# A change to a kernel

A Trainium2 kernel in raw Bass. Each change is traced through the code before it is run; then its result is given, and at the end why.

## The inputs

From the reference program:

~~~python
kernel_name = 'mk_seq_preln_d2_jaxref_r8_13ab1d'
~~~

The reference program's inputs, by name, type and shape:

~~~text
L0_attn_q: float32 [4, 256, 512]
L0_attn_w_qkv: float32 [6144, 512]
L0_attn_w_dense: float32 [512, 4096]
L0_ffn_A: float32 [64, 16, 512]
L0_ffn_B: float32 [64, 512, 16]
L0_ffn_Wr: float32 [64, 512]
L1_attn_Wq: float32 [4096, 512]
L1_attn_Wk: float32 [1024, 512]
L1_attn_Wv: float32 [1024, 512]
L1_attn_Wo: float32 [512, 4096]
L1_attn_q_norm_w: float32 [128]
L1_attn_k_norm_w: float32 [128]
L1_ffn_gate_q: int32 [1792, 512]
L1_ffn_gate_absmax: float32 [14336]
L1_ffn_up_q: int32 [1792, 512]
L1_ffn_up_absmax: float32 [14336]
L1_ffn_down_q: int32 [512, 1792]
L1_ffn_down_absmax: float32 [14336]
~~~

## The kernel

This version passes the check below. Parts that the changes do not touch are left out, as marked.

~~~python
import numpy as np
import concourse.bass as bass
from concourse import mybir
from contextlib import ExitStack
F32 = mybir.dt.float32
F32R = mybir.dt.float32r
I32 = mybir.dt.int32
ALU = mybir.AluOpType
ACT = mybir.ActivationFunctionType
AX = mybir.AxisListType
P = 128
BATCH, SEQ, D = 4, 256, 512
TOK = BATCH * SEQ
NT = TOK // P
DC = D // P
HALF = 512
GROUPS, HEADS = 8, 4
HD = 128
EXPERTS, RANK, TOPK = 64, 16, 16
ER = EXPERTS * RANK
EC = ER // P
FF = 1792
MT = FF // P
# ... lines 24 to 30 left out
EARLY = 2 * MT
# ... lines 32 to 41 left out
        up = down = np.float32(v)
        yield up
        for _ in range(count):
# ... lines 45 to 47 left out
    lines = []
# ... lines 49 to 66 left out
def slot_steps(b, rms):
    if rms:
        half, ahead = (0 if b in (1, 2) else 1), (0 if b == 0 else 1)
        tiles = [K, Q0, Q1] if b in (1, 3) else [Q2, Q3, V]
    else:
        half, ahead = (1, 0) if b in (0, 1) else (0, 1)
        tiles = [K, Q0, Q1] if b in (0, 2) else [Q2, Q3, V]
    t = [("tile", x, half, ahead) for x in tiles]
    roots = rms and b in (1, 3)
# ... lines 76 to 95 left out
def first_slot_steps(rms):
    softmax = [[("scores", 0), ("mask", 0), ("max", 0, 0)], [("max", 1, 0), ("exp", 0), ("normalise", 0)], [("exp", 1)]]
    if rms:
        s = [("q_rms", 1, 0), ("tile", Q2, 1, 0)] + softmax[0] + [("w_next", K)] + softmax[1] + [("tile", Q3, 1, 0)]
        s += [("w_next", Q0)] + softmax[2] + [("tile", V, 1, 0), ("normalise", 1), ("q_rms", 1, 1), ("w_next", Q1)]
        return s + [("v_turn", 1)] + [("w_next", X) for X in (Q2, Q3, V)] + [("transpose",)]
    s = softmax[0] + softmax[1][0:1] + [("tile", K, 1, 0)] + softmax[1][1:] + softmax[2] + [("tile", Q0, 1, 0)]
# ... lines 103 to 122 stand in the diff
def lead_steps(rms):
    if rms:
        s = [("norm_stats", [3]), ("tile", K, 0, 0), ("norm_root", [3], "dve"), ("norm_write", 3, "dve")]
        s += [("tile", Q0, 0, 0), ("tile", V, 0, 0), ("k_rms", 0), ("tile", Q1, 0, 0), ("v_turn", 0)]
        s += [("q_rms", 0, 0), ("tile", Q2, 0, 0), ("tile", Q3, 0, 0), ("norm_turn", 3), ("q_rms", 0, 1)]
        s += [("q_rms_turn", 0), ("tile", K, 1, 0), ("roots", 0), ("tile", Q0, 1, 0), ("k_rms", 1)]
        return s + [("tile", Q1, 1, 0), ("k_norm", 0)]
    s = [("norm_stats", list(range(BATCH))), ("norm_root", list(range(BATCH)), "all")]
    s += [("lead_write", "dve", [0, 1, 2]), ("lead_write", "act", [3]), ("lead_turn", [0, 1, 2, 3])]
    s += [("lead_write", "dve", [4, 5]), ("lead_write", "act", [6, 7]), ("warm",), ("tile", K, 0, 0)]
    s += [("lead_turn", [4, 5]), ("tile", Q0, 0, 0), ("lead_turn", [6, 7])]
# ... lines 134 to 145 stand in the diff
SIDE = 2
class Tally:
    def __init__(self):
        self.turns, self.n = 0, 0
    def up(self, by=1):
        self.n += by
    def value(self):
        return self.turns + self.n
# ... lines 154 to 159 left out
        before = self.last[bank]
# ... lines 161 to 167 left out
        for t, by in grows:
            t.turns = i * by
        body(i)
    for (t, by), n in zip(grows, starts):
# ... lines 172 to 175 left out
def build(nc, x_in, w_attn, w_dense, lora_a, lora_wr, lora_b, norm_w, codes, absmax, kept, out):
    with ExitStack() as ctx:
        def sem(name):
            return ctx.enter_context(nc.semaphore(name))
# ... lines 180 to 184 left out
        xt_hi = sb("xt_hi", [P, DC, TOK], F32R)
        xt_lo = sb("xt_lo", [P, DC, TOK], F32R)
# ... lines 187 to 204 left out
        s_ring_free = sem("s_ring_free")
        s_xn = sem("s_xn")
# ... lines 207 to 211 left out
        s_scores = sem("s_scores")
# ... lines 213 to 232 left out
        def mm3(o, l_hi, l_lo, r_hi, r_lo, start=True, stop=True):
            nc.tensor.matmul(o, l_lo, r_hi, start=start, stop=False)
            nc.tensor.matmul(o, l_hi, r_lo, start=False, stop=False)
            return nc.tensor.matmul(o, l_hi, r_hi, start=False, stop=stop)
        def as_f32(ap):
            return ap.bitcast(F32)
        pe_ring, act_ring, dve_ring, pool_ring = Ring(), Ring(), Ring(), Tally()
        ring_banks = [ring[:, 0, :], ring[:, 1, :], turned[:, 2, :, :].rearrange("p a b -> p (a b)")]
        act_hi, dve_hi, dve_chain, pool_chain = Tally(), Tally(), Tally(), Tally()
# ... lines 242 to 253 left out
        def roots(eng, link, y, v, tmp):
# ... lines 255 to 264 left out
        def pe_ring_bank(pe, side=False):
            bank, before = pe_ring.take(side)
            if not isinstance(pe_ring.turns, int) or before > 0:
                pe.wait_ge(s_ring_free, pe_ring.turns + before)
# ... lines 269 to 271 left out
        def act_ring_tile(act, side=False):
            bank, _ = act_ring.take(side)
            act.wait_ge(s_ring_full, act_ring.value())
# ... lines 275 to 278 left out
        def dve_ring_tile(dve, after_hi=False, side=False):
            bank, _ = dve_ring.take(side)
            if after_hi:
                dve_hi.up()
                dve.wait_ge(s_ring_hi, dve_hi.value())
            else:
                dve.wait_ge(s_ring_full, dve_ring.value())
            return ring_banks[bank]
        def dve_ring_free(ins):
# ... lines 288 to 293 stand in the diff
            for t in tiles:
                if dve_normed.n < NT:
                    dve.wait_ge(s_x[t], 16)
                elif t == tiles[0]:
                    dve.wait_ge(s_ring_free, dve_ring.value())
# ... lines 299 to 302 left out
                st = nc.vector.bn_aggr(mv[:, t, :], bn[:, t, :])
            st.then_inc(s_var, 1)
        def norm_root(eng, link, batches):
# ... lines 306 to 318 stand in the diff
                dve_vars.up()
            elif step[0] == "norm_root" and step[2] in ("dve", "all"):
                dve.wait_ge(s_var, dve_vars.value())
                norm_root(nc.vector, dve_link, step[1])
                if step[2] == "all":
                    tiles = slice(2 * step[1][0], 2 * step[1][-1] + 2)
                    nc.vector.scalar_tensor_tensor(shift[:, tiles], mv[:, tiles, 0], -1.0, rstd[:, tiles], ALU.mult,
                                                   ALU.mult).then_inc(s_shift, 1)
            elif step[0] == "norm_write" and step[2] == "dve":
                dve_norm_write(step[1])
            elif step[0] == "norm_turn":
                dve_norm_turn(dve, step[1])
        def pool_norm(pool, step):
            if step[0] == "norm_stats":
                pool_vars.up()
            elif step[0] == "norm_root" and step[2] == "pool":
                pool.wait_ge(s_var, pool_vars.value())
                norm_root(nc.gpsimd, pool_link, step[1])
                tiles = slice(2 * step[1][0], 2 * step[1][-1] + 2)
                pool_link(nc.gpsimd.tensor_tensor(shift[:, tiles], mv[:, tiles, 0], rstd[:, tiles], ALU.mult))
                nc.gpsimd.tensor_scalar(shift[:, tiles], shift[:, tiles], -1.0, 0.0, ALU.mult,
                                        ALU.add).then_inc(s_shift, 1)
            elif step[0] == "norm_turn":
                pool_ring.up(2)
# ... lines 343 to 350 stand in the diff
                pe_ring_done(ins)
            xt_at[b] = pe_ring.n
        def act_norm(act, step):
            if step[0] == "norm_root" and step[2] in ("pool", "all"):
                act_shifts.up()
            elif step[0] == "norm_write" and step[2] == "act":
                act.wait_ge(s_shift, act_shifts.value())
                act.wait_ge(s_ring_free, act_ring.value())
                for t in (2 * step[1], 2 * step[1] + 1):
                    nc.scalar.activation(xn[:, t % 2, :], x[:, t, :], ACT.Identity, bias=shift[:, t:t + 1],
                                         scale=rstd[:, t:t + 1]).then_inc(s_xn, 1)
            elif step[0] == "norm_turn":
                act_norm_turn(act, step[1])
        xt_at = [0] * BATCH
# ... lines 365 to 369 left out
        def dve_norm_turn(dve, b):
            for t in range(2 * b, 2 * b + 2):
                tile = dve_ring_tile(dve, after_hi=True)
                at = slice(t * P, (t + 1) * P)
# ... lines 374 to 391 left out
        s_deq = sem("s_dequantised")
        s_kept = sem("s_kept")
        lines = nf4_lines()
        def dequant_buffers(scope, name):
            lv = sb(f"lv_{name}", [P, 8, D], F32, scope)
            deq = sb(f"deq_{name}", [P, 2, D], F32, scope)
            return lv, deq
        def code_buffers(scope, name):
            code = sb(f"code_{name}", [P, 2, D], F32, scope)
            am = sb(f"absmax_{name}", [P, 2, D], F32, scope)
# ... lines 402 to 407 left out
        def pool_centre(pool, count, par, code):
            pool.wait_ge(s_codes[par], 48 * count)
            hold(nc.gpsimd)
            nc.gpsimd.tensor_scalar(code[:, par, :], code[:, par, :].bitcast(I32), -7.0, 1.0, ALU.add,
                                    ALU.mult).then_inc(s_centred, 1)
        def act_lines(act, j, par, half, code, lv):
            if half == 0:
                act.wait_ge(s_centred, j + 1)
            for q in range(4 * half, 4 * half + 4):
                scale, offset = lines[q]
                ins = nc.scalar.activation(lv[:, q, :], code[:, par, :], ACT.Copy, bias=offset, scale=scale)
            ins.then_inc(s_lines, 1)
        def dve_top(dve, j, half, lv):
            at = 4 * half
            dve.wait_ge(s_lines, 2 * j + half + 1)
            dve_link(nc.vector.scalar_tensor_tensor(lv[:, at:at + 2, :], lv[:, at:at + 2, :], 0.0,
                                                    lv[:, at + 2:at + 4, :], ALU.max, ALU.max))
            nc.vector.tensor_tensor(lv[:, at, :], lv[:, at, :], lv[:, at + 1, :], ALU.max).then_inc(s_tops, 1)
        def pool_value(pool, j, par, lv, deq, am):
            pool.wait_ge(s_tops, 2 * j + 2)
            hold(nc.gpsimd)
            pool_link(nc.gpsimd.tensor_tensor(deq[:, par, :], lv[:, 0, :], lv[:, 4, :], ALU.subtract))
            nc.gpsimd.tensor_tensor(deq[:, par, :], deq[:, par, :], am[:, par, :], ALU.mult).then_inc(s_deq, 1)
        RING_TURN = [2 * WT + 2 + 2 * BATCH, 2 * WT + 2 + 2 * BATCH + 2 + 4 + 2 + 2]
        def split_steps(pool, dst_hi, dst_lo, src, sem_done):
            hold(nc.gpsimd)
# ... lines 434 to 440 stand in the diff
            S0 = 32 * layer
            qt_hi = sb(f"qt_hi{layer}", [P, HEADS, TOK], F32R, scope)
            qt_lo = sb(f"qt_lo{layer}", [P, HEADS, TOK], F32R, scope)
            qt_f = sb(f"qt_f{layer}", [P, HEADS, BATCH, P], F32, scope)
# ... lines 445 to 450 left out
            p1 = sb(f"p1{layer}", [P, HEADS, SEQ], F32, scope)
# ... lines 452 to 454 left out
            ot_lo = sb(f"ot_lo{layer}", [P, 2, HEADS, P], F32R, scope)
            negmax = sb(f"negmax{layer}", [P, 2, HEADS], F32, scope)
            bias = sb(f"bias{layer}", [P, 2, HEADS], F32, scope)
# ... lines 458 to 463 stand in the diff
                k_raw = sb("k_raw", [P, 2, HALF], F32, scope)
                sumsq = xn
                ms = sb("ms", [P, HALF // P, ROWS], F32, scope)
                ms_tmp = sb("ms_tmp", [P, HALF // P, ROWS], F32, scope)
# ... lines 468 to 470 left out
            if not rms:
                lv, deq = dequant_buffers(scope, "early")
                code, am = code_buffers(scope, "early")
# ... lines 474 to 484 left out
            def pe_lead(pe, step):
                if step[0] == "lead_turn":
                    for t in step[1]:
# ... lines 488 to 491 left out
                        for c in range(DC):
                            at = slice(c * P, (c + 1) * P)
# ... lines 494 to 520 left out
            def pe_steps(pe, steps, g, b):
                n = None if b is None else S0 + 4 * g + b
                pe_ring.last = [pe_ring.n] * 3
                for step in steps:
# ... lines 525 to 593 left out
                    elif step[0] == "q_rms":
                        _, half, pair = step
# ... lines 596 to 618 left out
                    elif step[0] == "k_norm":
                        tile = pe_ring_bank(pe, side=True)
                        pe_roots.up()
                        pe.wait_ge(s_roots, pe_roots.value())
# ... lines 623 to 627 left out
                    elif step[0] == "transpose":
# ... lines 629 to 633 left out
                        for k in range(2):
                            if k == 1:
                                pe.wait_ge(s_ring_free, pe_ring.turns + pe_ring.last[SIDE])
                            for h in range(HEADS):
                                ins = nc.tensor.transpose(turned[:, 1 + k, h, :],
                                                          p1[:, h, k * P:(k + 1) * P], ident[:, :])
                            ins.then_inc(s_turned, 1)
            def act_steps(act, steps, g, b):
                n = None if b is None else S0 + 4 * g + b
# ... lines 643 to 648 stand in the diff
                        for j in range(3):
                            act.wait_ge(s_turned, 3 * (n - 1) + j + 1)
                            nc.scalar.copy(pt_hi[:, j, :, :], turned[:, j, :, :]).then_inc(s_pt_hi, 1)
                    elif step[0] in NORM_STEPS:
# ... lines 653 to 662 left out
                    elif step[0] == "pv":
                        for k in range(2):
                            act.wait_ge(s_pv, 2 * (n - 1) + k + 1)
                            nc.scalar.copy(ot_hi[:, k, :, :], turned[:, k, :, :]).then_inc(s_ot_hi, 1)
                    elif step[0] == "tile":
                        _, X, half, ahead = step
                        tile = act_ring_tile(act)
                        tile_b = tile.rearrange("p (b s) -> p b s", b=2)
                        cols = slice(half * HALF, (half + 1) * HALF)
                        if X == V:
                            continue
                        if rms:
                            if not isinstance(act_sq.value(), int) or act_sq.value() > 0:
                                act.wait_ge(s_sq_split, act_sq.value())
# ... lines 677 to 695 left out
                    elif step[0] == "ffn_hi":
                        act.wait_ge(s_ring_full, last_slots[1])
                        ffn_hi(act, step[1])
            def dve_steps(dve, steps, g, b):
                n = None if b is None else S0 + 4 * g + b
# ... lines 701 to 706 stand in the diff
                        for j in range(3):
                            dve.wait_ge(s_pt_hi, 3 * (n - 1) + j + 1)
                            nc.vector.tensor_tensor(pt_lo[:, j, :, :], turned[:, j, :, :],
                                                    as_f32(pt_hi[:, j, :, :]), ALU.subtract).then_inc(s_pt_lo, 1)
                    elif step[0] in NORM_STEPS:
                        dve_norm(dve, step)
                    elif step[0] == "mask":
                        of = b + step[1]
                        dve.wait_ge(s_scores, n + step[1] + 1)
# ... lines 716 to 757 left out
                    elif step[0] == "tile":
# ... lines 759 to 769 left out
                        else:
# ... lines 771 to 773 left out
                            hi, lo = (kt_hi[:, cols], kt_lo[:, cols]) if X == K else \
                                (qt_hi[:, X - Q0, cols], qt_lo[:, X - Q0, cols])
                            dve_ring_free(nc.vector.tensor_tensor(lo, tile, as_f32(hi), ALU.subtract))
                    elif step[0] == "v_turn":
                        tile = dve_ring_tile(dve, after_hi=True, side=True)
                        at = slice(4 * step[1], 4 * step[1] + 4)
# ... lines 780 to 795 left out
                    elif step[0] == "roots":
                        half = step[1]
                        dve.wait_ge(s_ring_free, dve_ring.turns + dve_ms[0])
# ... lines 799 to 804 left out
                        nc.vector.tensor_tensor(q_slope[:, half, :, :], ms[:, :, 0:HEADS],
                                                of_group.unsqueeze(1).to_broadcast([P, HALF // P, HEADS]),
                                                ALU.mult).then_inc(s_roots, 1)
                        dve.wait_ge(s_roots, dve_roots.value())
# ... lines 809 to 818 left out
            def pool_steps(pool, steps, g, b, refill=True, final=False):
                if b is not None:
                    squares_used[0] = pool_ring.n
                if b is None and rms:
                    pool_roots.up()
# ... lines 824 to 829 stand in the diff
                        pool_norm(pool, step)
                    if step[0] in ("k_rms", "q_rms"):
                        squares_used[0] = pool_ring.n
                    if step[0] == "tile":
                        _, X, half, ahead = step
                        if rms and X != V:
                            pool_sq.up()
                            part = half if X == K else (half + 1 + X - Q0) % 2
                            pool.wait_ge(s_sq, pool_sq.value())
# ... lines 839 to 841 left out
                        if half == 1 and refill and not held(b, X):
                            pool.wait_ge(s_ring_full, pool_ring.value())
                            pool_split_w(pool, X)
                    elif step[0] == "roots_done":
                        pool_roots.up()
                        pool.wait_ge(s_roots, pool_roots.value())
                    elif step[0] == "w_next" and refill:
                        pool.wait_ge(s_ring_full, pool_ring.value())
                        pool_split_w(pool, step[1])
                    elif step[0] == "k_norm":
                        cols = slice(step[1] * HALF, (step[1] + 1) * HALF)
                        keys = k_raw[:, step[1], :]
                        pool.wait_ge(s_ring_free, pool_ring.value())
# ... lines 855 to 871 left out
            def sp_keep(sp, g, b, final):
                j, par = 4 * g + b - 1, (b - 1) % 2
# ... lines 874 to 892 left out
            def walk(eng, do, grows, pool_like=False):
                xn_lead[0] = p1[:, :, :].rearrange("p h k -> p (h k)").rearrange("p (t d) -> p t d", d=D) if rms else None
                do(eng, lead_steps(rms), 0, None)
                xn_lead[0] = None
                lead2[0] = True
                do(eng, first_slot_steps(rms), 0, 0)
                lead2[0] = False
                last = GROUPS - 1
                def turn(g, **more):
                    for b in (1, 2, 3):
                        do(eng, slot_steps(b, rms), g, b, **more)
                    do(eng, slot_steps(0, rms), g + 1, 0, **more)
                if pool_like:
                    turn_loop(eng, last - 1, grows, turn)
                    turn(last - 1, refill=not rms, final=True)
                else:
                    turn_loop(eng, last, grows, turn)
                if do is pe_steps:
                    last_slots[layer] = pe_ring.n
                for b in (1, 2, 3):
                    do(eng, last_slot_steps(b, rms), last, b)
                do(eng, tail_steps(rms), GROUPS, 0)
# ... lines 915 to 960 left out
        def sp_load_wd(sp, group):
            for h in range(HEADS):
                if not (isinstance(sp_wd.turns, int) and sp_wd.n < 2):
                    sp.wait_ge(s_wd, sp_wd.value() - 1)
# ... lines 965 to 984 left out
        UNITS = ER // 256
        def expert_steps():
            ranks = lambda b: [("ranks", b, u) for u in range(UNITS)]
            def gated(b):
                units = [("gated", b, u) for u in range(UNITS)]
# ... lines 990 to 998 stand in the diff
            s += gated(3) + [("norm_write", 1, "act"), ("out", 2), ("norm_turn", 1)] + norm_begin([2], "pool")
            s += [("norm_write", 2, "act"), ("out", 3), ("norm_turn", 2)]
            return s
        def experts(scope):
            a_hi = sb("a_hi", [P, DC, AW], F32R, scope)
            a_lo = sb("a_lo", [P, DC, AW], F32R, scope)
            ranks = sb("ranks", [P, EC, SEQ], F32, scope)
# ... lines 1006 to 1011 left out
            top = sb("top", [P, 2, 2, 8], F32, scope)
# ... lines 1013 to 1022 left out
            gated = [tuple(w[:, :, :].rearrange("p h d -> p (h d)").rearrange("p (c q) -> p c q", q=SEQ)
                           for w in (wd_hi, wd_lo))]
            gated.append(tuple(sb(f"gated_{name}", [P, EC, SEQ], F32R, scope) for name in ("hi", "lo")))
# ... lines 1026 to 1028 left out
            def piece(step):
                p = step[1]
                if step[0] == "split_b":
                    at = slice(2 * p, 2 * p + 2)
                    return b_raw[:, at, :], b_hi[:, at, :], b_lo[:, at, :], s_lora_raw[1], UNITS + 1 + p + 1
                at = slice(EXPERTS + 256 * (p - 1), EXPERTS + 256 * p) if p else slice(0, EXPERTS)
# ... lines 1035 to 1043 left out
            def pe_steps(eng, steps):
# ... lines 1045 to 1164 left out
            def pool_steps(eng, steps):
                for step in steps:
                    if step[0] == "spread":
                        eng.wait_ge(s_scores, GROUPS * BATCH)
                        ones = ranks[0:EXPERTS, EC // 2:EC, :].rearrange("p c d -> p (c d)")
                        pool_link(nc.gpsimd.memset(ones, 1.0))
                        pool_link(nc.gpsimd.affine_select(out=ones, in_=ones, compare_op=ALU.is_ge, fill=0.0, base=0,
                                                          pattern=[[1, ER]], channel_multiplier=-RANK))
                        pool_link(nc.gpsimd.affine_select(out=ones, in_=ones, compare_op=ALU.is_ge, fill=0.0,
                                                          base=RANK - 1, pattern=[[-1, ER]], channel_multiplier=RANK))
                        nc.gpsimd.tensor_scalar(spread[:, :], ones, 1.0, 0.0, ALU.mult, ALU.add).then_inc(s_spread, 1)
                    elif step[0] == "gated":
                        eng.wait_ge(s_gated_hi, UNITS * step[1] + step[2] + 1)
                        at = slice(2 * step[2], 2 * step[2] + 2)
                        hi, lo = gated[step[1] % 2]
                        nc.gpsimd.tensor_tensor(lo[:, at, :], ranks[:, at, :], as_f32(hi[:, at, :]),
                                                ALU.subtract).then_inc(s_gated_lo, 1)
                    elif step[0] == "scores":
                        pool_ring.up()
                    elif step[0] == "out":
                        pool_ring.up(2)
                        if step[1] == 2:
                            third_out[0] = pool_ring.n
                    elif step[0] in NORM_STEPS:
                        pool_norm(eng, step)
# ... lines 1190 to 1256 left out
        TILES = 6
# ... lines 1258 to 1260 left out
        s_wq = sem("s_wq")
        s_gu = sem("s_gate_up")
        s_silu = sem("s_silu")
        s_h = sem("s_h")
        s_h_hi = sem("s_h_hi")
        s_h_lo = sem("s_h_lo")
        s_dn = sem("s_dn")
        s_added = sem("s_added")
        wq_hi = w_hi[:, :, :, :].rearrange("p t c d -> p t (c d)")
        wq_lo = w_lo[:, :, :, :].rearrange("p t c d -> p t (c d)")
        ffn_in = {}
        def ffn_source(k):
            return ffn_in["stage"][:, k, :] if k < 4 else ffn_in["deq"][:, k - 4, :]
        def ffn_hi(act, k, i=0):
            if k < 4:
                act.wait_ge(s_staged[k], 16 * (i + 1))
            else:
                act.wait_ge(s_deq, EARLY + 2 * i + k - 4 + 1)
            nc.scalar.copy(wq_hi[:, k, :], ffn_source(k)).then_inc(s_wq_hi, 1)
        def ffn_lo(pool, k, i=0):
            pool.wait_ge(s_wq_hi, TILES * i + k + 1)
            hold(nc.gpsimd)
            nc.gpsimd.tensor_tensor(wq_lo[:, k, :], ffn_source(k), as_f32(wq_hi[:, k, :]),
                                    ALU.subtract).then_inc(s_wq, 1)
        def nf4(scope):
            lv, deq = dequant_buffers(scope, "late")
            sg = sb("sg", [P, 2, HALF], F32, scope)
            hf = sb("hf", [P, 2, HALF], F32, scope)
            h_hi = sb("h_hi", [P, 2, TOK], F32R, scope)
            h_lo = sb("h_lo", [P, 2, TOK], F32R, scope)
            sb("up_to_the_second_attention", [P, 14488], F32, scope)
            stage = sb("stage", [P, 4, D], F32, scope)
            code, am = code_buffers(scope, "late")
            ffn_in["stage"], ffn_in["deq"] = stage, deq
            gu = [tuple(turned[:, k, :, :].rearrange("p a b -> p (a b)") for k in range(2)),
                  tuple(scores1[:, k:k + 2, :].rearrange("p a b -> p (a b)") for k in (0, 2))]
            dn = [ring[:, 0, :], ring[:, 1, :], scores0[:, :, :].rearrange("p a b -> p (a b)"),
                  turned[:, 2, :, :].rearrange("p a b -> p (a b)")]
            def tops(par, ahead):
                return [("top", par, 0, ahead), ("top", par, 1, ahead), ("value", par, ahead)]
            def splits(ahead, *tiles):
                return [("hi", k, ahead) for k in tiles] + [("lo", k, ahead) for k in tiles]
# ... lines 1303 to 1307 left out
            def downs(more):
                s = [("down", 0)]
                if more:
                    s = [("centre", 0, 1)] + s + [("lines", 0, 0, 1), ("lines", 0, 1, 1)]
                return s + [("add", 0)] + (tops(0, 1) if more else []) + [("down", 1), ("add", 1)]
# ... lines 1313 to 1328 stand in the diff
                if not isinstance(v, int) or v >= low:
                    eng.wait_ge(s, v)
            def sp(eng):
                def load_codes(n, par):
# ... lines 1333 to 1335 left out
                def codes_after(n):
                    eng.wait_ge(s_deq, EARLY + n - 1)
                def stage_after(i):
                    for k in range(4):
                        eng.wait_ge(s_wq, TILES * (i - 1) + k + 1)
# ... lines 1341 to 1359 left out
                for t in range(NT):
                    eng.wait_ge(s_added, NT * LAST + t + 1)
                    eng.dma_start(out[t * P:(t + 1) * P, :], x[:, t, :]).then_inc(s_out, 16)
                eng.wait_ge(s_out, 16 * NT)
            def slot_used(eng, i, k, ahead):
                if k in (0, 1):
                    eng.wait_ge(s_gu, 2 * (4 * i + 2) + 2)
                elif k in (2, 3):
# ... lines 1368 to 1473 stand in the diff
        last_slots = [0, 0]
        a_scope, b_scope, c_scope, d_scope = ExitStack(), ExitStack(), ExitStack(), ExitStack()
        with a_scope:
# ... lines 1477 to 1485 left out
        def _(pe):
# ... lines 1487 to 1499 left out
        def _(act):
# ... lines 1501 to 1505 left out
        def _(dve):
# ... lines 1507 to 1516 left out
        def _(pool):
# ... lines 1518 to 1598 left out
~~~

## The check

Each version is built for the chip and then run in the instruction-level simulator with its race detector on. The run must end, and the outputs must be finite and agree with the reference within bounds. A version can fail by a data race, a semaphore race, a deadlock, NaN or inf, wrong values, a read of memory that it has not written, or a refusal by the build. The simulator fills memory that was never written with NaN and refuses most reads of bytes that still belong to an earlier tile. The race detector takes semaphore waits and drains, with what follows from them, as order. Queue order serves between TensorE's matmuls and transposes, except in the row-tile case below; on another engine it does not order a compute instruction's write after an earlier compute instruction's read, whatever the distance. It also counts as data races, when nothing orders them, two engines on one PSUM bank and 32-partition quadrant, reads included; two matmuls from different row tiles of one tiling mode into one bank and quadrant; and two Pool instructions in which different Q7 cores both read or both write the same 16 partitions, the cores being counted from each operand's start partition. A wait on an engine's compute instruction covers its earlier compute instructions. Most reads of SBUF or PSUM bytes last written under another tensor's name are refused, padding included.

## Change 1, to the kernel above

~~~diff
--- before.py
+++ after.py
@@ -103,20 +103,20 @@
     return s + [("normalise", 1), ("tile", Q1, 1, 0), ("dq_first",), ("transpose",)]
 def last_slot_steps(b, rms):
     if b == 1 and not rms:
-        return [step for step in slot_steps(1, rms) if step[0][0:3] != "dq_"][:-1] + [("scores", 1), ("transpose",)]
-    s = [("pt_split",)] + ([("norm_write", 0, "act")] if b == 3 else []) + ([("scores", 0)] if b == 1 else [])
+        return [step for step in slot_steps(1, rms) if step[0][0:3] != "dq_"] + [("scores", 1)]
+    s = [("ffn", ("centre", 0, 0))] if rms and b == 3 else []
+    s += [("pt_split",)] + ([("norm_write", 0, "act")] if b == 3 else []) + ([("scores", 0)] if b == 1 else [])
     if rms and b == 1:
-        s += [("q_rms_turn", 1), ("pv",), ("mask", 0)]
+        s += [("q_rms_turn", 1), ("mask", 0), ("pv",), ("max", 0, 0), ("exp", 0), ("max", 1, 0), ("roots", 1), ("normalise", 0)]
+        s += [("exp", 1), ("out", 0), ("k_norm", 1), ("normalise", 1)]
     else:
-        s += [("mask", 0), ("pv",)] + ([("norm_turn", 0)] if b == 3 else [])
-    s += [("max", 0, 0), ("exp", 0), ("max", 1, 0)] + ([("roots", 1)] if rms and b == 1 else [])
-    s += norm_begin([b - 2], "pool") if b >= 2 else []
-    splits = [("expert", ("split_a", p)) for p in range(3)] if b == 3 and not rms else []
-    s += [("normalise", 0), ("exp", 1), ("normalise", 1)] + splits[0:2] + [("out", 0)] + splits[2:3]
+        s += [("mask", 0), ("pv",)] + ([("norm_turn", 0)] if b == 3 else []) + ([("ffn", ("lines", 0, 0, 0))] if rms and b == 3 else [])
+        s += [("max", 0, 0), ("exp", 0), ("max", 1, 0)] + (norm_begin([b - 2], "pool") if b >= 2 else [])
+        splits = [("expert", ("split_a", p)) for p in range(3)] if b == 3 and not rms else []
+        s += [("normalise", 0), ("exp", 1), ("normalise", 1)] + splits[0:2] + [("out", 0)] + splits[2:3]
     if rms and b in (1, 2):
         s += [("ffn_hi", k) for k in (2 * b - 2, 2 * b - 1)] + [("ffn_lo", k) for k in (2 * b - 2, 2 * b - 1)]
-    s += [("out", 1)] + ([("k_norm", 1)] if rms and b == 1 else []) + ([("scores", 1)] if b < 3 else [])
-    return s + [("transpose",)]
+    return s + [("out", 1), ("transpose",)] + ([("scores", 1)] if b < 3 else [])
 def norm_begin(batches, who):
     s = [("norm_stats", batches), ("norm_root", batches, who)]
     return s + ([("norm_write", batches[0], "dve")] if who == "dve" else [])
@@ -134,12 +134,13 @@
     return s + [("tile", x, 0, 0) for x in (Q1, Q2, Q3, V)] + [("v_turn", 0)]
 def tail_steps(rms):
     if rms:
-        s = [("pt_split",), ("norm_write", 1, "act"), ("pv",), ("norm_turn", 1)] + norm_begin([2], "pool")
-        return s + [("out", 0), ("out", 1), ("norm_write", 2, "act")]
+        s = [("pt_split",), ("norm_write", 1, "act"), ("pv",), ("norm_turn", 1), ("ffn", ("lines", 0, 1, 0))]
+        s += norm_begin([2], "pool") + [("ffn", ("top", 0, half, 0)) for half in range(2)] + [("out", 0), ("out", 1)]
+        return s + [("norm_write", 2, "act"), ("ffn", ("value", 0, 0))]
     s = [("pt_split",), ("expert", ("split_a", 3)), ("norm_write", 1, "act"), ("expert", ("spread",))]
-    s += [("expert", ("ranks", 0, 0)), ("pv",), ("norm_turn", 1), ("expert", ("split_a", 4))]
-    s += norm_begin([2], "pool") + [("expert", ("ranks", 0, 1)), ("out", 0), ("out", 1), ("norm_write", 2, "act")]
-    return s
+    s += [("expert", ("ranks", 0, 0)), ("pv",), ("norm_turn", 1), ("expert", ("scores", 0)), ("expert", ("split_a", 4))]
+    s += norm_begin([2], "pool") + [("expert", ("ranks", 0, 1)), ("out", 0), ("expert", ("turn_scores", 0))]
+    return s + [("expert", ("router", 0)), ("out", 1), ("norm_write", 2, "act")]
 RING_STEPS = ("tile", "k_rms", "v_turn", "q_rms", "q_rms_turn", "k_norm", "out")
 LEAD_STEPS = ("lead_write", "lead_turn", "warm")
 NORM_STEPS = ("norm_stats", "norm_root", "norm_write", "norm_turn")
@@ -288,6 +289,7 @@
             ins.then_inc(s_ring_free, 1)
         s_var = sem("s_var")
         s_shift = sem("s_shift")
+        s_xn_last = sem("s_xn_last")
         dve_normed, pe_normed, dve_vars, pool_vars, act_shifts = Tally(), Tally(), Tally(), Tally(), Tally()
         def dve_norm_stats(dve, batches):
             tiles = [t for b in batches for t in (2 * b, 2 * b + 1)]
@@ -306,13 +308,15 @@
             tiles = slice(2 * batches[0], 2 * batches[-1] + 2)
             link(eng.tensor_scalar(var_eps[:, tiles], mv[:, tiles, 1], LN_EPS, None, ALU.add))
             roots(eng, link, rstd[:, tiles], var_eps[:, tiles], newton[:, tiles])
-        xn_lead = [None]
+        xn_lead, xn_last = [None], [None]
         def xn_of(t):
+            if t // 2 == BATCH - 1 and xn_last[0] is not None:
+                return xn_last[0][:, t % 2, :]
             return xn[:, t % 2, :] if xn_lead[0] is None else xn_lead[0][:, t % 2, :]
         def dve_norm_write(b):
             for t in (2 * b, 2 * b + 1):
                 nc.vector.tensor_scalar(xn_of(t), x[:, t, :], mv[:, t, 0:1], rstd[:, t:t + 1],
-                                  ALU.subtract, ALU.mult).then_inc(s_xn, 1)
+                                  ALU.subtract, ALU.mult).then_inc(s_xn if xn_last[0] is None else s_xn_last, 1)
         def dve_norm(dve, step):
             if step[0] == "norm_stats":
                 dve_norm_stats(dve, step[1])
@@ -343,8 +347,11 @@
         def pe_norm_turn(pe, b):
             for t in range(2 * b, 2 * b + 2):
                 tile = pe_ring_bank(pe)
-                pe_normed.up()
-                pe.wait_ge(s_xn, pe_normed.value())
+                if xn_last[0] is not None and b == BATCH - 1:
+                    pe.wait_ge(s_xn_last, t - 2 * b + 1)
+                else:
+                    pe_normed.up()
+                    pe.wait_ge(s_xn, pe_normed.value())
                 for c in range(DC):
                     ins = nc.tensor.transpose(tile[:, c * P:(c + 1) * P], xn_of(t)[:, c * P:(c + 1) * P],
                                               ident[:, :])
@@ -434,7 +441,7 @@
             pool_link(nc.gpsimd.tensor_scalar(dst_hi, src, 1.0, 0.0, ALU.mult, ALU.add))
             nc.gpsimd.tensor_tensor(dst_lo, src, as_f32(dst_hi), ALU.subtract).then_inc(sem_done, 1)
         ROWS = HEADS + 1
-        behind_first = {}
+        behind_first, behind_second = {}, {}
         def attention(layer, scope):
             rms = layer == 1
             ring_turn = RING_TURN[layer]
@@ -458,6 +465,7 @@
             sums = sb(f"sums{layer}", [P, 2, HEADS], F32, scope)
             rsum = sb(f"rsum{layer}", [P, 2, HEADS], F32, scope)
             if rms:
+                ffn_in["xn_last"] = p1[:, :, :].rearrange("p h k -> p (h k)").rearrange("p (t d) -> p t d", d=D)
                 sq = sb("sq", [P, HALF], F32, scope)
                 sq_hi = sb("sq_hi", [P, 2, HALF], F32R, scope)
                 sq_lo = sb("sq_lo", [P, 2, HALF], F32R, scope)
@@ -643,6 +651,8 @@
                 for step in steps:
                     if step[0] == "expert":
                         behind_first["act"](act, [step[1]])
+                    elif step[0] == "ffn":
+                        behind_second["act"](act, [step[1]], 0)
                     elif step[0] in LEAD_STEPS:
                         act_lead(act, step)
                     elif step[0] == "pt_split":
@@ -701,6 +711,8 @@
                 for step in steps:
                     if step[0] == "expert":
                         behind_first["dve"](dve, [step[1]])
+                    elif step[0] == "ffn":
+                        behind_second["dve"](dve, [step[1]], 0)
                     elif step[0] in LEAD_STEPS:
                         dve_lead(dve, step)
                     elif step[0] == "pt_split":
@@ -824,6 +836,8 @@
                 for step in steps:
                     if step[0] == "expert":
                         behind_first["pool"](pool, [step[1]])
+                    elif step[0] == "ffn":
+                        behind_second["pool"](pool, [step[1]], 0)
                     elif step[0] in RING_STEPS:
                         pool_ring.up()
                     elif step[0] in NORM_STEPS:
@@ -990,9 +1004,11 @@
                 if b == BATCH - 1:
                     return units
                 return [("turn_gates", b), ("scores", b + 1)] + units[0:1] + [("turn_scores", b + 1)] + units[1:]
-            s = [("scores", 0)] + ranks(0)[2:3] + [("turn_scores", 0), ("norm_turn", 2), ("router", 0)]
-            s += norm_begin([3], "pool") + ranks(0)[3:4] + [("norm_write", 3, "act")]
-            s += gated(0) + [("norm_turn", 3), ("router", 1)] + [("split_b", p) for p in range(UNITS)] + ranks(1) + [("out", 0)]
+            s = ranks(0)[2:3] + [("norm_turn", 2)] + norm_begin([3], "pool") + ranks(0)[3:4] + gated(0)
+            s += [("norm_write", 3, "act"), ("router", 1)]
+            for p in range(UNITS):
+                s += [("split_b", p)] + ranks(1)[p:p + 1] + ([("norm_turn", 3)] if p == 1 else [])
+            s += [("out", 0)]
             s += gated(1) + [("router", 2)] + norm_begin([0], "pool") + ranks(2)
             s += [("norm_write", 0, "act"), ("out", 1), ("norm_turn", 0)] + gated(2)
             s += [("router", 3)] + norm_begin([1], "pool") + ranks(3)[0:3] + [("turn_gates", 3)] + ranks(3)[3:4]
@@ -1313,16 +1329,17 @@
             def rest(more):
                 s = half_unit(1) + splits(0, 5) + half_unit(2) + (splits(1, 0, 1) if more else [])
                 return s + half_unit(3) + (splits(1, 2, 3) if more else []) + downs(more)
-            opening = [("centre", 0, 0), ("centre", 1, 0), ("unit", 0), ("lines", 0, 0, 0), ("lines", 0, 1, 0)]
-            opening += [("norm_stats", [3]), ("norm_root", [3], "dve"), ("norm_turn", 2), ("norm_write", 3, "dve")]
-            opening += [("silu", 0), ("h", 0), ("h_hi", 0), ("norm_turn", 3), ("h_lo", 0)]
-            opening += tops(0, 0) + [("unit", 1), ("lines", 1, 0, 0), ("silu", 1), ("top", 1, 0, 0), ("h", 1)]
-            opening += [("h_hi", 1), ("lines", 1, 1, 0), ("h_lo", 1), ("top", 1, 1, 0), ("value", 1, 0)]
+            opening = [("centre", 1, 0), ("unit", 0), ("norm_stats", [3]), ("norm_root", [3], "dve")]
+            opening += [("norm_write", 3, "dve"), ("norm_turn", 2), ("silu", 0), ("h", 0), ("h_hi", 0), ("norm_turn", 3)]
+            opening += [("h_lo", 0), ("unit", 1), ("lines", 1, 0, 0), ("silu", 1), ("h", 1), ("h_hi", 1)]
+            opening += [("lines", 1, 1, 0), ("top", 1, 0, 0), ("h_lo", 1), ("top", 1, 1, 0), ("value", 1, 0)]
             opening += half_unit(2) + splits(0, 4, 5) + splits(1, 0, 1) + half_unit(3) + splits(1, 2, 3) + downs(True)
             middle = [("centre", 1, 0)] + splits(0, 4) + [("unit", 0)] + second_tile(0) + rest(True)
             closing = [("centre", 1, 0)] + splits(0, 4) + [("unit", 0)] + second_tile(0) + rest(False)
             def walk(eng, do, grows=()):
+                xn_last[0] = ffn_in["xn_last"]
                 do(eng, opening, 0)
+                xn_last[0] = None
                 turn_loop(eng, LAST - 1, grows, lambda i: do(eng, middle, i + 1))
                 do(eng, closing, LAST)
             def above(eng, s, v, low=1):
@@ -1368,106 +1385,108 @@
                     eng.wait_ge(s_gu, 2 * (4 * i + 3) + 2)
                 else:
                     above(eng, s_dn, NT * (i + ahead))
+            def act_steps(eng, steps, i):
+                for step in steps:
+                    if step[0] == "silu":
+                        u = 4 * i + step[1]
+                        eng.wait_ge(s_gu, 2 * u + 1)
+                        above(eng, s_h, u - 1)
+                        nc.scalar.activation(sg[:, step[1] % 2, :], gu[step[1] % 2][0],
+                                             ACT.Silu).then_inc(s_silu, 1)
+                    elif step[0] == "h_hi":
+                        u = 4 * i + step[1]
+                        eng.wait_ge(s_h, u + 1)
+                        mm, half = step[1] % 2, step[1] // 2
+                        nc.scalar.copy(h_hi[:, mm, half * HALF:(half + 1) * HALF],
+                                       hf[:, step[1] % 2, :]).then_inc(s_h_hi, 1)
+                    elif step[0] == "lines":
+                        _, par, half, ahead = step
+                        if isinstance(i, int) and i == 0 and (par, half, ahead) == (0, 0, 0):
+                            eng.wait_ge(s_scores, 2 * GROUPS * BATCH)
+                        eng.wait_ge(s_deq, EARLY + 2 * (i + ahead) + par)
+                        act_lines(eng, EARLY + 2 * (i + ahead) + par, par, half, code, lv)
+                    elif step[0] in NORM_STEPS:
+                        act_norm(eng, step)
+                    elif step[0] == "hi":
+                        slot_used(eng, i, step[1], step[2])
+                        ffn_hi(eng, step[1], i + step[2])
             def act(eng):
-                def do(eng, steps, i):
-                    for step in steps:
-                        if step[0] == "silu":
-                            u = 4 * i + step[1]
-                            eng.wait_ge(s_gu, 2 * u + 1)
-                            above(eng, s_h, u - 1)
-                            nc.scalar.activation(sg[:, step[1] % 2, :], gu[step[1] % 2][0],
-                                                 ACT.Silu).then_inc(s_silu, 1)
-                        elif step[0] == "h_hi":
-                            u = 4 * i + step[1]
-                            eng.wait_ge(s_h, u + 1)
-                            mm, half = step[1] % 2, step[1] // 2
-                            nc.scalar.copy(h_hi[:, mm, half * HALF:(half + 1) * HALF],
-                                           hf[:, step[1] % 2, :]).then_inc(s_h_hi, 1)
-                        elif step[0] == "lines":
-                            _, par, half, ahead = step
-                            eng.wait_ge(s_deq, EARLY + 2 * (i + ahead) + par)
-                            act_lines(eng, EARLY + 2 * (i + ahead) + par, par, half, code, lv)
-                        elif step[0] in NORM_STEPS:
-                            act_norm(eng, step)
-                        elif step[0] == "hi":
-                            slot_used(eng, i, step[1], step[2])
-                            ffn_hi(eng, step[1], i + step[2])
-                eng.wait_ge(s_scores, 2 * GROUPS * BATCH)
-                walk(eng, do)
+                walk(eng, act_steps)
+            def pool_steps(eng, steps, i):
+                for step in steps:
+                    if step[0] in NORM_STEPS:
+                        pool_norm(eng, step)
+                    elif step[0] == "centre":
+                        _, par, ahead = step
+                        pool_centre(eng, EARLY // 2 + i + ahead + 1, par, code)
+                    elif step[0] == "value":
+                        _, par, ahead = step
+                        above(eng, s_wq, TILES * (i + ahead - 1) + 4 + par + 1)
+                        pool_value(eng, EARLY + 2 * (i + ahead) + par, par, lv, deq, am)
+                    elif step[0] == "lo":
+                        ffn_lo(eng, step[1], i + step[2])
             def pool(eng):
-                def do(eng, steps, i):
-                    for step in steps:
-                        if step[0] in NORM_STEPS:
-                            pool_norm(eng, step)
-                        elif step[0] == "centre":
-                            _, par, ahead = step
-                            pool_centre(eng, EARLY // 2 + i + ahead + 1, par, code)
-                        elif step[0] == "value":
-                            _, par, ahead = step
-                            above(eng, s_wq, TILES * (i + ahead - 1) + 4 + par + 1)
-                            pool_value(eng, EARLY + 2 * (i + ahead) + par, par, lv, deq, am)
-                        elif step[0] == "lo":
-                            ffn_lo(eng, step[1], i + step[2])
-                walk(eng, do, [(pool_chain, 2)])
+                walk(eng, pool_steps, [(pool_chain, 2)])
+            def dve_steps(eng, steps, i):
+                for step in steps:
+                    if step[0] in NORM_STEPS:
+                        dve_norm(eng, step)
+                    elif step[0] == "h":
+                        u = 4 * i + step[1]
+                        eng.wait_ge(s_silu, u + 1)
+                        eng.wait_ge(s_gu, 2 * u + 2)
+                        nc.vector.tensor_tensor(hf[:, step[1] % 2, :], sg[:, step[1] % 2, :],
+                                                gu[step[1] % 2][1], ALU.mult).then_inc(s_h, 1)
+                    elif step[0] == "h_lo":
+                        u = 4 * i + step[1]
+                        mm, half = step[1] % 2, step[1] // 2
+                        cols = slice(half * HALF, (half + 1) * HALF)
+                        eng.wait_ge(s_h_hi, u + 1)
+                        nc.vector.tensor_tensor(h_lo[:, mm, cols], hf[:, step[1] % 2, :],
+                                                as_f32(h_hi[:, mm, cols]), ALU.subtract).then_inc(s_h_lo, 1)
+                    elif step[0] == "top":
+                        _, par, half, ahead = step
+                        dve_top(eng, EARLY + 2 * (i + ahead) + par, half, lv)
+                    elif step[0] == "add":
+                        for t in range(4 * step[1], 4 * step[1] + 4):
+                            eng.wait_ge(s_dn, NT * i + t + 1)
+                            nc.vector.tensor_tensor(x[:, t, :], x[:, t, :], dn[t % 4], ALU.add).then_inc(s_added, 1)
             def dve(eng):
-                def do(eng, steps, i):
-                    for step in steps:
-                        if step[0] in NORM_STEPS:
-                            dve_norm(eng, step)
-                        elif step[0] == "h":
-                            u = 4 * i + step[1]
-                            eng.wait_ge(s_silu, u + 1)
-                            eng.wait_ge(s_gu, 2 * u + 2)
-                            nc.vector.tensor_tensor(hf[:, step[1] % 2, :], sg[:, step[1] % 2, :],
-                                                    gu[step[1] % 2][1], ALU.mult).then_inc(s_h, 1)
-                        elif step[0] == "h_lo":
-                            u = 4 * i + step[1]
-                            mm, half = step[1] % 2, step[1] // 2
-                            cols = slice(half * HALF, (half + 1) * HALF)
-                            eng.wait_ge(s_h_hi, u + 1)
-                            nc.vector.tensor_tensor(h_lo[:, mm, cols], hf[:, step[1] % 2, :],
-                                                    as_f32(h_hi[:, mm, cols]), ALU.subtract).then_inc(s_h_lo, 1)
-                        elif step[0] == "top":
-                            _, par, half, ahead = step
-                            dve_top(eng, EARLY + 2 * (i + ahead) + par, half, lv)
-                        elif step[0] == "add":
-                            for t in range(4 * step[1], 4 * step[1] + 4):
-                                eng.wait_ge(s_dn, NT * i + t + 1)
-                                nc.vector.tensor_tensor(x[:, t, :], x[:, t, :], dn[t % 4], ALU.add).then_inc(s_added, 1)
-                walk(eng, do, [(dve_chain, 4)])
+                walk(eng, dve_steps, [(dve_chain, 4)])
+            def pe_steps(eng, steps, i):
+                for step in steps:
+                    if step[0] == "unit":
+                        k = step[1]
+                        u, mm, half = 4 * i + k, k % 2, k // 2
+                        cols = slice(half * HALF, (half + 1) * HALF)
+                        if isinstance(i, int) and i == 0 and mm == 0:
+                            eng.wait_ge(s_ring_free, xt_at[2 * half + 1])
+                        above(eng, s_h, u - 1)
+                        for kind in range(2):
+                            w = 2 * mm + kind
+                            if half == 0:
+                                eng.wait_ge(s_wq, TILES * i + w + 1)
+                            for c in range(DC):
+                                at = slice(c * P, (c + 1) * P)
+                                ins = mm3(gu[k % 2][kind], wq_hi[:, w, at], wq_lo[:, w, at], xt_hi[:, c, cols],
+                                          xt_lo[:, c, cols], start=c == 0, stop=c == DC - 1)
+                            ins.then_inc(s_gu, 1)
+                    elif step[0] == "down":
+                        eng.wait_ge(s_h_lo, 4 * i + 2 * step[1] + 2)
+                        if step[1] == 0:
+                            eng.wait_ge(s_wq, TILES * i + TILES)
+                        for t in range(4 * step[1], 4 * step[1] + 4):
+                            above(eng, s_added, NT * i + t - 3)
+                            for mm in range(2):
+                                at = slice(t * P, (t + 1) * P)
+                                ins = mm3(dn[t % 4], h_hi[:, mm, at], h_lo[:, mm, at], wq_hi[:, 4 + mm, :],
+                                          wq_lo[:, 4 + mm, :], start=mm == 0, stop=mm == 1)
+                            ins.then_inc(s_dn, 1)
+                    elif step[0] == "norm_turn":
+                        pe_norm_turn(eng, step[1])
             def pe(eng):
-                def do(eng, steps, i):
-                    for step in steps:
-                        if step[0] == "unit":
-                            k = step[1]
-                            u, mm, half = 4 * i + k, k % 2, k // 2
-                            cols = slice(half * HALF, (half + 1) * HALF)
-                            if isinstance(i, int) and i == 0 and mm == 0:
-                                eng.wait_ge(s_ring_free, xt_at[2 * half + 1])
-                            above(eng, s_h, u - 1)
-                            for kind in range(2):
-                                w = 2 * mm + kind
-                                if half == 0:
-                                    eng.wait_ge(s_wq, TILES * i + w + 1)
-                                for c in range(DC):
-                                    at = slice(c * P, (c + 1) * P)
-                                    ins = mm3(gu[k % 2][kind], wq_hi[:, w, at], wq_lo[:, w, at], xt_hi[:, c, cols],
-                                              xt_lo[:, c, cols], start=c == 0, stop=c == DC - 1)
-                                ins.then_inc(s_gu, 1)
-                        elif step[0] == "down":
-                            eng.wait_ge(s_h_lo, 4 * i + 2 * step[1] + 2)
-                            if step[1] == 0:
-                                eng.wait_ge(s_wq, TILES * i + TILES)
-                            for t in range(4 * step[1], 4 * step[1] + 4):
-                                above(eng, s_added, NT * i + t - 3)
-                                for mm in range(2):
-                                    at = slice(t * P, (t + 1) * P)
-                                    ins = mm3(dn[t % 4], h_hi[:, mm, at], h_lo[:, mm, at], wq_hi[:, 4 + mm, :],
-                                              wq_lo[:, 4 + mm, :], start=mm == 0, stop=mm == 1)
-                                ins.then_inc(s_dn, 1)
-                        elif step[0] == "norm_turn":
-                            pe_norm_turn(eng, step[1])
-                walk(eng, do)
+                walk(eng, pe_steps)
+            behind_second["act"], behind_second["dve"], behind_second["pool"] = act_steps, dve_steps, pool_steps
             return pe, act, dve, pool, sp
         attention_tiles = [0, 0]
         attention_starts, third_out = [0, 0], [0]
~~~

### Trace

1. The hunks in order.
   - `last_slot_steps`: for rms and b == 1, `k_norm 1` moves between the outs and `mask` moves before `pv`. `transpose` now precedes `scores 1`. For rms and b == 3, `centre` and `lines` of FFN tile 28 are added.
   - `tail_steps`: the rms tail gains `lines 0 1`, two `top`s and `value`. The first layer's tail gains expert `scores 0`, `turn_scores 0` and `router 0`.
   - Norm code: a semaphore `s_xn_last` and a switch `xn_last` send batch 3's normalised tiles to another buffer.
   - `attention`: `ffn_in["xn_last"]` is a view of `p1`. ACT, DVE and Pool gain an "ffn" branch.
   - Expert list: `scores 0`, `turn_scores 0` and `router 0` leave. `norm_write 3` follows `gated(0)`. `split_b p` alternates with `ranks(1)`, with `norm_turn 3` at p == 1.
   - `nf4`: the opening is shortened and reordered, the `do` bodies become named functions, and ACT's `s_scores` wait moves into `lines`.

2. Do the names exist when used? `behind_second` is filled at the end of `nf4`, and the "ffn" branches run at emission. `ffn_hi` in attention already looks up `ffn_in["stage"]` at emission, and only `nf4` sets it, so `nf4` runs before the second attention's steps are emitted. `ffn_in["xn_last"]` is set when `attention(1)` is called and is read in `walk`. `ffn_in = {}` stands in the outer function body, before the scopes. The names are bound.

3. Is `lv_late` written too early? `lv_late` is the first buffer in `nf4`: 8 * 512 * 4 = 16384 B. `qt_hi1`, first in attention, is 4 * 1024 * 4 = 16384 B. The removed wait `eng.wait_ge(s_scores, 2 * GROUPS * BATCH)` fits that overlay; the exact bases are left out. The new `lines` branch for (0, 0, 0) at i == 0 waits for `s_scores` = 64. Layer 1's last scores is `("scores", 1)` in b == 2, with n = 32 + 28 + 2 = 62 and slot 63, so the 64th increment comes at the end of b == 2. ACT reaches the wait in b == 3, after PE has that work behind it. There is no cycle, and `qt_hi` has no later reader.

4. Counts for tile j = EARLY = 28. Pool `centre` waits `s_codes[0]` at 48 * 15 and makes `s_centred` 29. ACT waits `s_deq` 28, then `s_centred` 29; half 0 makes `s_lines` 57 and half 1, in the tail, makes it 58. DVE's tops wait 57 and 58 and make `s_tops` 57 and 58. Pool's `value` waits `s_tops` 58 and makes `s_deq` 29. Its `above` argument is 6 * (-1) + 5 = -1, which skips the wait, as no earlier tile lies in late `deq`. Then `lines 1 0 0` waits `s_deq` 29, so `lv` is free again. `centre 1` makes `s_centred` 30. The chain agrees.

5. `deq_late` and the Pool write: it begins 16384 B in, on `qt_lo`, also read by scores. Pool waits `s_tops`, which follows DVE's wait on `s_lines`, which follows ACT's wait on `s_scores` 64. That order is transitive.

6. Can these steps deadlock? In b == 3 Pool issues `centre` first and ACT's `lines` come after `norm_turn 0`; `centre` waits only for the code DMA and its own chain. SP's order for the late codes is left out (lines 1333 to 1359). The staged tiles from the same `sp` routine are already consumed in slots 1 and 2. In the tail DVE does `norm_stats [2]` before the tops, so Pool's `norm_root` gets `s_var`. ACT's `lines 0 1` sits after `norm_turn 1`, whose DVE part also precedes the tops. Pool's `value` is last. No cycle shows.

7. Does `norm_write 3` on DVE overwrite `p1` while PE still transposes it? The last reader is slot 63's `transpose`. In the tail, n = 64, and DVE's `pt_split` waits `s_pt_hi` up to 3 * 63 + 3. ACT raised those after `s_turned` 3 * 63 + j + 1 for all three j, so the transposes from `p1` are complete. DVE reaches `norm_write 3` later. The bytes are read by PE under `p1`'s own view; the pad tensor over them is not written in the printed lines.

8. The split semaphore: DVE increments `s_xn_last` to 1 and 2; PE waits `t - 2 * b + 1` = 1, 2. `pe_normed` is not raised for that batch, and DVE no longer raises `s_xn` there, so `norm_turn 2` waits only on ACT's writes. Two engines no longer feed that count together. The switch is cleared after the opening. For t = 4, 5 the test `t // 2 == 3` is false, so `xn` is used.

9. `norm_write 3` now directly follows `norm_root`. Could `rstd` be stale? The Trainium skill's Vector engine page warns that a same-engine read of a small statistic without a wait is stale. `lead_steps` and `norm_begin` with "dve" already put the pair adjacent, and `roots` takes the link; its last lines are left out. The `x` rows are held by `dve.wait_ge(s_ring_free, dve_ring.value())`, after `out 1` as before.

10. The rms b == 1 slot. `k_norm` takes the side bank `turned[:, 2]`. `pv` precedes it on PE, and `transpose` into that bank waits `pe_ring.last[SIDE]`. All engines walk one list, so the ring order agrees. `roots 1` precedes `k_norm` on DVE, giving PE its `s_roots`. `scores 1` still comes after `k_norm`. With `transpose` first, scores are issued after PE's wait for normalise, which only tightens the order. For non-rms b == 1 the list keeps its own final step and appends `scores 1`.

11. The first layer's tail. Expert `scores 0` needs batch 0's xT, from `norm_turn 0` in slot 3; Pool raises its ring count inside `behind_first`. The banks and buffers of `turn_scores` and `router` are left out (lines 1045 to 1164 and 1006 to 1022), so an overlay on a live attention buffer cannot be excluded. `ranks 0 0` and `spread` already ran in this tail. In the expert list, `norm_write 3` by ACT waits `act_ring.value()`, past `norm_turn 2`; `norm_turn 3` follows it on every engine. `split_b` precedes `out 0`, its consumer.

12. Weighing: every printed count and overlay closes. The riskiest new access is ACT's write of `lv_late` during the second attention, closed by `eng.wait_ge(s_scores, 2 * GROUPS * BATCH)`. Next is `p1`, closed by DVE's `s_pt_hi` waits. The unseen router buffers leave a residual risk of a data race. The forecast is a pass.

Verdict before the run: it passes the check (chance of passing: 71 in 100).

### Result

The version passed the check. It also gave the right result on a Trainium2 chip.

## Why change 1 passed

A near version failed with a semaphore race:

~~~text
SemaphoreRace: DVE (I-6836) increments semaphore 114:s_xn from 22 to 23 and is not ordered after PE (I-3268)'s wait for it >= 21, which can be met by Activation (I-4841) (incremented it to 21) and also by this update: on hardware the wait may pass after either.
~~~

From that version to this one:

~~~diff
--- before.py
+++ after.py
@@ -290,4 +290,5 @@
         s_var = sem("s_var")
         s_shift = sem("s_shift")
+        s_xn_last = sem("s_xn_last")
         dve_normed, pe_normed, dve_vars, pool_vars, act_shifts = Tally(), Tally(), Tally(), Tally(), Tally()
         def dve_norm_stats(dve, batches):
@@ -316,5 +317,5 @@
             for t in (2 * b, 2 * b + 1):
                 nc.vector.tensor_scalar(xn_of(t), x[:, t, :], mv[:, t, 0:1], rstd[:, t:t + 1],
-                                  ALU.subtract, ALU.mult).then_inc(s_xn, 1)
+                                  ALU.subtract, ALU.mult).then_inc(s_xn if xn_last[0] is None else s_xn_last, 1)
         def dve_norm(dve, step):
             if step[0] == "norm_stats":
@@ -347,6 +348,9 @@
             for t in range(2 * b, 2 * b + 2):
                 tile = pe_ring_bank(pe)
-                pe_normed.up()
-                pe.wait_ge(s_xn, pe_normed.value())
+                if xn_last[0] is not None and b == BATCH - 1:
+                    pe.wait_ge(s_xn_last, t - 2 * b + 1)
+                else:
+                    pe_normed.up()
+                    pe.wait_ge(s_xn, pe_normed.value())
                 for c in range(DC):
                     ins = nc.tensor.transpose(tile[:, c * P:(c + 1) * P], xn_of(t)[:, c * P:(c + 1) * P],
~~~

The place most likely to break is batch 3's normalisation in the `opening` list. The old order was `("norm_turn", 2), ("norm_write", 3, "dve")`, so DVE passed batch 2's turn, which uses tiles PE had transposed after its own waits, before it incremented `s_xn`. The new list puts `("norm_write", 3, "dve")` first. It may do so because `xn_of` now gives batch 3 the `p1` view, so the data in `xn` no longer collide.

The count still would. ACT's batch 2 writes bring `s_xn` to 21 and 22, and PE waits for 21 and then 22. In the near version DVE's batch 3 writes also went to `s_xn`; the message shows one taking it from 22 to 23, unordered after PE's wait for 21. Had DVE come first, PE could have passed and transposed `xn` before ACT wrote it.

`.then_inc(s_xn if xn_last[0] is None else s_xn_last, 1)` and `pe.wait_ge(s_xn_last, t - 2 * b + 1)` prevent this. DVE alone raises `s_xn_last` to 1 and 2, and `pe_normed` skips that batch. The deciding rule, that a wait met by one engine's increment must not also be met, in its place, by an unordered increment from another engine, comes from the message.

The trace in hindsight. Step 8 decided it: DVE alone raises `s_xn_last` to 1 and 2, and "`norm_turn 2` waits only on ACT's writes". It did not say that the reordering had removed the old protection, and step 12 named the write of `lv_late` as the riskiest access instead. The recounted 64 scores, `s_codes` 48 * 15, `s_tops` 58 and the argument -1 all hold. Steps 3 and 5 rest on left-out buffer bases, step 6 partly on the left-out SP order, step 9 on the end of `roots`, step 10 on a left-out final step, and step 11 on left-out router buffers. The passing check and the correct chip result settle those doubts for this version as run.

To carry over. When a producer's write moves ahead of another engine's turn because it gained its own buffer, check whether it still increments a semaphore shared with the other producer: the consumer's earlier wait could then be met by the wrong engine, unless the moved increment is ordered after that wait or after the increments it counts.
